# A change to a kernel

A Trainium2 kernel in Tile. Each change is traced through the code before it is run; then its result is given, and at the end why.

## The inputs

From the reference program:

~~~python
kernel_name = 'mk_cond_resid_d4_seqx_r4_9c0c0f'
~~~

The reference program's inputs, by name, type and shape:

~~~text
x: float32 [32, 64, 512]
itok_B_1_198: int32 [32]
itok_B_0_3: int32 [32]
itok_B_0_6: int32 [32]
itok_Bx257_0_4111: int32 [32, 257]
itok_B_37_3939: int32 [32]
L0_cond_weights: float32 [200, 64, 64]
L1_cond_W_base: float32 [512, 512]
L1_cond_Wt: float32 [512, 512]
L1_cond_A: float32 [4, 16, 512]
L1_cond_B_w: float32 [4, 512, 16]
L1_cond_Wp: float32 [512, 512]
L1_cond_scaling: float32 [4]
L2_cond_W: float32 [512, 512]
L2_cond_A: float32 [8, 16, 512]
L2_cond_Bm: float32 [8, 512, 16]
L2_cond_scalings: float32 [8]
L3_cond_Wq: float32 [512, 512]
L3_cond_Wk: float32 [256, 512]
L3_cond_Wv: float32 [256, 512]
L3_cond_Wo: float32 [512, 512]
L3_cond_q_norm_scale: float32 [64]
L3_cond_k_norm_scale: float32 [64]
L3_cond_k_blocks: float32 [4112, 4, 16, 64]
L3_cond_v_blocks: float32 [4112, 4, 16, 64]
~~~

## The kernel

This version passes the check below. Parts that the changes do not touch are left out, as marked.

~~~python
from contextlib import ExitStack
import concourse.bass as bass
import concourse.tile as tile
from concourse import mybir
from concourse._compat import with_exitstack
from concourse.masks import make_identity
F32 = mybir.dt.float32
I32 = mybir.dt.int32
AF = mybir.ActivationFunctionType
ALU = mybir.AluOpType
AX = mybir.AxisListType
PSUM = bass.MemoryType.PSUM
DRAM = bass.MemoryType.DRAM
B, T, D = 32, 64, 512
P = 128
NT = B * T // P
NC = D // P
H, G, HD = 8, 4, 64
BLOCK, NBLK, WINDOW = 16, 257, 256
WBLK = 21
WPOS = WBLK * BLOCK
KC = WPOS // 3
ENT = 5
E1, R1, E2, R2 = 4, 16, 8, 16
KV1, KVB = 3, 8
SCALE = 256.0**-0.5
EPS = 1e-6
BIG = 1e30
ROUND = 12582912.0
TWO_PI = 6.283185307179586
PI_1, PI_2, PI_3 = 6.28125, 0.0019350051879882812, 3.0199159819567e-07
PI_MAX = 3.1415925
@with_exitstack
def cond_resid_kernel(
    ctx: ExitStack,
    tc: tile.TileContext,
    x: bass.AP,
# ... lines 38 to 57 left out
    kns: bass.AP,
    cache: bass.AP,
    invf: bass.AP,
    out: bass.AP,
):
    nc = tc.nc
    ctx.enter_context(
        tc.manual_schedule(
            engines={mybir.EngineType.PE, mybir.EngineType.Pool, mybir.EngineType.SP}
# ... lines 67 to 72 left out
    const = ctx.enter_context(tc.tile_pool(name="const", bufs=1))
    wts = ctx.enter_context(tc.tile_pool(name="wts", bufs=1))
    keep = ctx.enter_context(tc.tile_pool(name="keep", bufs=1))
    dram = ctx.enter_context(tc.tile_pool(name="dram", bufs=1, space=DRAM))
    phase = ExitStack()
    lin = phase.enter_context(tc.tile_pool(name="lin", bufs=1))
    xs = phase.enter_context(tc.tile_pool(name="xs", bufs=2))
    ps_stack = ExitStack()
    ps_mm = ps_stack.enter_context(tc.tile_pool(name="ps_mm", bufs=8, space=PSUM))
    def far_side(stack, name, bufs):
        pool = tc.tile_pool(name=name, bufs=bufs, side="right", reuse_waits="tile")
        return stack.enter_context(pool)
    kvp = far_side(ctx, "kvp", KV1)
    newkv = dram.tile([B * T, 2 * G * HD], F32, name="newkv")
    windows = {b: dram.tile([KC, 6 * G * HD], F32, name=f"window{b}") for b in range(KV1, B)}
    ranked = dram.tile([E1 * R1 + E2 * R2, D], F32, name="ranked")
    def bank(name):
        return ps_mm.tile([P, 512], F32, tag="mm", name=name)
    cond_i = const.tile([P, B], I32, name="cond_i")
    kv_i = const.tile([P, B], I32, name="kv_i")
    kvq_i = const.tile([P, 1], I32, name="kvq_i")
    N1 = E1 * R1
    NG, GT = 4, 512
    PER = GT // P
    w0g = [lin.tile([P, PER, HD], F32, name=f"w0g{n}") for n in range(NG)]
    wds = [lin.tile([P, PER, P], F32, name=f"wd{n}") for n in range(2)]
    wq_s = wts.tile([P, NC, D], F32, name="wq_s")
    wkv_s = wts.tile([P, NC, D], F32, tag="kvo", name="wkv_s")
    prep_stack = ExitStack()
    prep = prep_stack.enter_context(tc.tile_pool(name="prep", bufs=1))
    NF = HD // 2
    ang = prep.tile([P, NT, NF], F32, name="ang")
    turns = prep.tile([P, NT * NF], F32, name="turns")
    red = prep.tile([P, NT * NF], F32, name="red")
    wbT_s = prep.tile([P, NC, D], F32, name="wbT_s")
    wb_s = prep.tile([P, NC, D], F32, name="wb_s")
    w2_s = prep.tile([P, NC, D], F32, name="w2_s")
    a2_s = prep.tile([P, NC, P], F32, name="a2_s")
    a1_s = prep.tile([P, NC, 2, N1], F32, name="a1_s")
    wt_s = prep.tile([P, NC, D], F32, name="wt_s")
    b1_s = prep.tile([P, NC, N1], F32, name="b1_s")
    wp_s = prep.tile([P, NC, D], F32, name="wp_s")
    iv = prep.tile([P, HD // 2], F32, name="iv")
    tab_i = prep.tile([P, NBLK], I32, name="tab_i")
    x0s = {}
    def load_rows(t, src, eng):
        eng.dma_start(t, src.rearrange("(c p) n -> p c n", p=P))
    def load_x(i):
        x0s[i] = xs.tile([P, D], F32, tag="x0", name=f"x0_{i}", bufs=6)
        nc.sync.dma_start(x0s[i], x[i * P : (i + 1) * P, :])
    part_i = const.tile([P, 1], I32, name="part_i")
    nc.gpsimd.iota(part_i, [[0, 1]], base=0, channel_multiplier=1)
    def part(op, by, name):
        ti = const.tile([P, 1], I32, name=name + "_i")
        nc.vector.tensor_scalar(ti, part_i, by, None, op0=op)
        tf = const.tile([P, 1], F32, name=name)
        nc.vector.tensor_copy(tf, ti)
        return tf
    t_p = part(ALU.bitwise_and, T - 1, "t_p")
    off_p = part(ALU.bitwise_and, BLOCK - 1, "off_p")
    e_p = part(ALU.logical_shift_right, 4, "e_p")
    q_p = part(ALU.logical_shift_right, 5, "q_p")
    eps_t = const.tile([P, 1], F32, name="eps_t")
    nc.vector.memset(eps_t, EPS * HD)
    seen = const.tile([P, 1], F32, name="seen")
    for c in range(NC):
        eng = nc.scalar if c % 2 else nc.sync
        eng.dma_start(wbT_s[:, c, :], wbT[c * P : (c + 1) * P, :])
    nc.sync.dma_start(cond_i, cond.partition_broadcast(P))
    nc.scalar.copy(seen, eps_t)
    for c in range(NC):
        nc.sync.dma_start(w2_s[:, c, :], w2T[c * P : (c + 1) * P, :])
    for q in range(4):
        nc.sync.dma_start(kvq_i[q * B : (q + 1) * B, :], kvlen.unsqueeze(1))
# ... lines 147 to 152 left out
    load_rows(a2_s, a2T, nc.sync)
    nc.sync.dma_start(iv, invf.partition_broadcast(P))
    adapters = []
    for name, idx, scal, ne in (("m_l1", idx1, scal1, E1), ("m_l2", idx2, scal2, E2)):
        ii = prep.tile([P, B], I32, name=name + "_i")
        nc.sync.dma_start(ii, idx.partition_broadcast(P))
        sb = prep.tile([P, ne], F32, name=name + "_s")
        nc.sync.dma_start(sb, scal.partition_broadcast(P))
        adapters.append((name, ne, ii, sb))
    for i in range(4):
        load_x(i)
    ident = const.tile([P, P], F32, name="ident")
    make_identity(nc, ident)
    for wd in wds:
        nc.gpsimd.memset(wd, 0.0)
    ones = const.tile([P, P], F32, name="ones")
    nc.vector.memset(ones, 1.0)
    cond_f = const.tile([P, B], F32, name="cond_f")
    nc.vector.tensor_copy(cond_f, cond_i)
    wrow = const.tile([P, NT], I32, name="wrow")
    for h in range(2):
        rows = slice(h * T, (h + 1) * T)
        mine = cond_f.rearrange("p (i h) -> p h i", h=2)[rows, h, :]
        nc.vector.tensor_scalar(
            wrow[rows, :], mine, float(T), t_p[rows, :], op0=ALU.mult, op1=ALU.add
        )
    def keep_given(w, c):
        diag = w[:, c, c * P : (c + 1) * P]
        nc.vector.tensor_tensor(diag, diag, ident, op=ALU.add)
    def product_T(f, w, name):
        pt = bank(name)
        for k in range(NC):
            nc.tensor.matmul(pt, lhsT=f(k), rhs=w[:, k, :], start=k == 0, stop=k == NC - 1)
        return pt
    for c in range(NC):
        keep_given(wbT_s, c)
    turned_w = [bank(f"pw_{k}") for k in range(NC)]
    for n in range(24):
        nc.tensor.transpose(turned_w[n % NC][:, :P], ident, ident)
    for ic in range(NC):
        for k in range(NC):
            nc.tensor.transpose(
                turned_w[k][:, ic * P : (ic + 1) * P], wbT_s[:, ic, k * P : (k + 1) * P], ident
            )
    for k in range(NC):
        copy = nc.scalar.copy if k % 2 else nc.vector.tensor_copy
        copy(wb_s[:, k, :], turned_w[k])
        keep_given(w2_s, k)
    def gather_w0(j):
        for n in range(PER):
            i = j * PER + n
            nc.gpsimd.indirect_dma_start(
                out=w0g[j][:, n, :],
                out_offset=None,
                in_=w0,
                in_offset=bass.IndirectOffsetOnAxis(ap=wrow[:, i : i + 1], axis=0),
            )
    WQ = WBLK // 3
    def iota_f(shape, pattern, base, mult, name, pool=prep):
        t = pool.tile(shape, F32, name=name)
        nc.gpsimd.iota(
            t, pattern, base=base, channel_multiplier=mult, allow_small_or_imprecise_dtypes=True
        )
        return t
    dist = iota_f([P, WPOS], [[-1, WPOS]], 0, 0, "dist", const)
    io_e = iota_f([P, R1], [[1, R1]], 0, 0, "io_e")
    io_slot = iota_f([P, NBLK], [[1, NBLK]], 0, 0, "io_slot")
    io_w = iota_f([P, WQ], [[1, WQ]], -WQ, 0, "io_w")
    ent_t = iota_f([KC, B, ENT], [[0, B], [BLOCK, ENT]], 0, 0, "ent_t")
    ent_base = iota_f([KC, B, ENT], [[T, B], [0, ENT]], 1, 0, "ent_base")
    sel = prep.tile([WQ, KC], F32, name="sel")
    nc.gpsimd.memset(sel, 1.0)
    nc.gpsimd.affine_select(
        sel, sel, [[1, KC]], ALU.is_ge, 0.0, base=0, channel_multiplier=-BLOCK
    )
    nc.gpsimd.affine_select(
        sel, sel, [[-1, KC]], ALU.is_ge, 0.0, base=BLOCK - 1, channel_multiplier=BLOCK
    )
    for j in range(2):
        gather_w0(j)
    for i in range(4, 6):
        load_x(i)
    nc.sync.dma_start(ranked[N1:, :], b2)
    def blocks_of(ki, n, name):
        p1 = const.tile([n, ki.shape[1]], I32, name=name + "_p1")
        nc.vector.tensor_scalar(p1, ki, 1, None, op0=ALU.add)
        nc.vector.tensor_scalar(p1, p1, 4, None, op0=ALU.arith_shift_right)
        ws = const.tile([n, ki.shape[1]], F32, name=name + "_ws")
        nc.vector.tensor_scalar(ws, p1, -float(BLOCK), 0.0, op0=ALU.add, op1=ALU.max)
        nc.vector.tensor_scalar(ws, ws, float(NBLK - WBLK), None, op0=ALU.min)
        s0i = const.tile([n, ki.shape[1]], I32, name=name + "_s0i")
        nc.vector.tensor_scalar(s0i, ki, 4, None, op0=ALU.arith_shift_right)
        s0 = const.tile([n, ki.shape[1]], F32, name=name + "_s0")
        nc.vector.tensor_copy(s0, s0i)
        return ws, s0
    wsc, s0c = blocks_of(kvq_i, P, "col")
    tab_f = prep.tile([P, NBLK], F32, name="tab_f")
    nc.vector.tensor_copy(tab_f, tab_i)
    first_q = const.tile([P, 1], F32, name="first_q")
    nc.vector.tensor_scalar(first_q, q_p, 0.0, None, op0=ALU.is_equal)
    origin = const.tile([P, 1], F32, name="origin")
    nc.vector.scalar_tensor_tensor(origin, s0c, float(WQ), wsc, op0=ALU.add, op1=ALU.subtract)
    nc.vector.scalar_tensor_tensor(origin, origin, first_q, wsc, op0=ALU.mult, op1=ALU.add)
    nc.vector.scalar_tensor_tensor(origin, q_p, float(WQ), origin, op0=ALU.mult, op1=ALU.add)
    want = prep.tile([P, WQ], F32, name="want")
    nc.vector.tensor_scalar(want, io_w, origin, None, op0=ALU.add)
    win = prep.tile([P, WQ], F32, name="win")
    hit = prep.tile([P, NBLK], F32, name="hit")
    for w in range(WQ):
        nc.vector.scalar_tensor_tensor(
            hit,
# ... lines 264 to 271 left out
    kv_f = const.tile([P, B], F32, name="kv_f")
    nc.vector.tensor_copy(kv_f, kv_i)
    pos = const.tile([P, NT], F32, name="pos")
    for h in range(2):
        rows = slice(h * T, (h + 1) * T)
        mine = kv_f.rearrange("p (i h) -> p h i", h=2)[rows, h, :]
        nc.vector.tensor_scalar(pos[rows, :], mine, t_p[rows, :], None, op0=ALU.add)
    nc.vector.tensor_scalar(dist, dist, t_p, None, op0=ALU.add)
    ws, s0 = blocks_of(kv_i, P, "row")
    kvmod = const.tile([P, B], F32, name="kvmod")
    nc.vector.scalar_tensor_tensor(kvmod, s0, -float(BLOCK), kv_f, op0=ALU.mult, op1=ALU.add)
    ncent = const.tile([P, B], F32, name="ncent")
    nc.vector.scalar_tensor_tensor(ncent, ws, -float(BLOCK), kv_f, op0=ALU.mult, op1=ALU.add)
    nc.vector.tensor_scalar(ncent, ncent, -(WINDOW - 1) / 2.0, None, op0=ALU.add)
    mm_s = lin.tile([P, NC, D], F32, name="mm_s")
    SETS, Q = B // 4, 4
    a_sel = lin.tile([P, NC, B, 2, R1], F32, name="a_sel")
    b_sel = {}
    m2T = prep.tile([P, D], F32, name="m2T")
    c12T = prep.tile([P, P], F32, name="c12T")
    p1 = prep.tile([N1, D], F32, name="p1")
    pbT = prep.tile([P, NC, N1], F32, name="pbT")
    nc.vector.memset(c12T, 0.0)
    winT = prep.tile([WQ, P], F32, name="winT")
    entd = prep.tile([B, B, ENT], F32, name="entd")
    def turn_win():
        pw = bank("pw")
        nc.tensor.transpose(pw[:WQ, :P], win, ident)
        nc.vector.tensor_copy(winT, pw[:WQ, :P])
        nc.vector.tensor_tensor(
            entd,
            ident[:B, :B].unsqueeze(2).to_broadcast([B, B, ENT]),
            win[:B, :ENT].unsqueeze(1).to_broadcast([B, B, ENT]),
            op=ALU.mult,
        )
    blk = const.tile([KC, 3 * B], F32, name="blk")
    old_row = const.tile([KC, 3 * B], I32, name="old_row")
    ent_blk = const.tile([KC, B * ENT], F32, name="ent_blk")
    def block_numbers():
        pb = bank("pb")
        nc.tensor.matmul(pb[:KC, : 3 * B], lhsT=sel, rhs=winT[:, B:], start=True, stop=True)
        nc.tensor.matmul(
            pb[:KC, 3 * B : 3 * B + B * ENT],
            lhsT=ones[:B, :KC],
            rhs=entd.rearrange("b c j -> b (c j)"),
            start=True,
            stop=True,
        )
        nc.vector.tensor_copy(blk, pb[:KC, : 3 * B])
        nc.vector.tensor_scalar(
            old_row, blk, float(BLOCK), off_p[:KC, :], op0=ALU.mult, op1=ALU.add
        )
        nc.vector.tensor_copy(ent_blk, pb[:KC, 3 * B : 3 * B + B * ENT])
    pms = [bank(f"pm_{ic}") for ic in range(NC)]
    for at in range(NC * NC):
        k, ic = divmod(at, NC)
        if at == 11:
            turn_win()
        if at == 14:
            block_numbers()
        nc.tensor.matmul(
            pms[ic],
            lhsT=wb_s[:, k, ic * P : (ic + 1) * P],
            rhs=w2_s[:, k, :],
            start=k == 0,
            stop=k == NC - 1,
        )
    for ic in range(NC):
        nc.scalar.copy(mm_s[:, ic, :], pms[ic])
    kvts, fetched = {}, []
    def gather_old(b):
        t = kvp.tile([KC, 3, 2 * G * HD], F32, tag="kvt", name=f"old_{b}")
        rows = const.tile([KC, 3], I32, name=f"at_{b}")
        nc.vector.tensor_copy(rows, old_row.rearrange("k (c b) -> k b c", c=3)[:, b, :])
        for c in range(3):
            nc.gpsimd.indirect_dma_start(
                out=t[:, c, :],
                out_offset=None,
                in_=cache,
                in_offset=bass.IndirectOffsetOnAxis(ap=rows[:, c : c + 1], axis=0),
            )
        for last in fetched:
            nc.sync.dma_start(windows[last], kvts[last].rearrange("k c n -> k (c n)"))
        fetched[:] = [b] if b >= KV1 else []
        kvts[b] = t
    old = list(range(B))[::-1]
    def gather_some(n):
        for _ in range(n):
            if old:
                gather_old(old.pop(0))
    gather_some(1)
    def product_64(f, w, dst, name):
        pt = bank(name)
        for k in (0, 2, 1, 3):
            h = k // 2 * N1
            nc.tensor.matmul(
                pt[h : h + N1, :], lhsT=f[:, k, :], rhs=w[:, k, :], start=k % 2 == 0, stop=k % 2 == 1
            )
        other = prep.tile([N1, D], F32, name=name + "_b")
        nc.scalar.copy(other, pt[N1:, :])
        return lambda: nc.vector.tensor_tensor(dst, pt[:N1, :], other, op=ALU.add)
    same_r = const.tile([P, R1], F32, name="same_r")
    nc.vector.tensor_scalar(same_r, io_e, off_p, None, op0=ALU.is_equal)
    at_i = const.tile([P, 1], I32, name="at_i")
    nc.vector.tensor_scalar(
        at_i, part_i, 4, E1 - 1, op0=ALU.logical_shift_right, op1=ALU.bitwise_and
    )
    e1_p = const.tile([P, 1], F32, name="e1_p")
    nc.vector.tensor_copy(e1_p, at_i)
    masks, index_f = [], []
    for (name, ne, ii, sb), ep in zip(adapters, (e1_p, e_p)):
        fi = prep.tile([P, B], F32, name=name + "_f")
        nc.vector.tensor_copy(fi, ii)
        index_f.append(fi)
        sx = prep.tile([P, ne], F32, name=name + "_x")
        sp = prep.tile([P, 1], F32, name=name + "_p")
# ... lines 388 to 396 left out
        m = prep.tile([P, B], F32, name=name)
        nc.vector.tensor_scalar(m, fi, ep, sp, op0=ALU.is_equal, op1=ALU.mult)
        masks.append(m)
    pick1 = prep.tile([P, B, R1], F32, name="pick1")
    pick2 = prep.tile([P, B, R1], F32, name="pick2")
# ... lines 402 to 408 left out
    m1T = prep.tile([P, D], F32, name="m1T")
# ... lines 410 to 412 left out
    pb1 = prep.tile([N1, D], F32, name="pb1")
    add_pb1 = product_64(b1_s, wp_s, pb1, "pb1p")
    xTs = {}
    def weights0(j):
        wd = wds[j % 2]
        for h in range(2):
            half = slice(h * T, (h + 1) * T)
            nc.vector.tensor_tensor(
                wd[half, :, half],
                w0g[j][half, :, :],
                ident[half, half].unsqueeze(1).to_broadcast([T, PER, T]),
                op=ALU.add,
            )
    def layer0(j):
        wd = wds[j % 2]
        t = xs.tile([P, NC, GT], F32, tag="xT", name=f"x1T_{j}", bufs=2)
        p0s = [bank(f"p0_{j}_{c}") for c in range(NC)]
        by_chunk = [(c, n) for c in range(NC) for n in range(PER)]
        for c, n in by_chunk if j else sorted(by_chunk, key=lambda at: at[1]):
            nc.tensor.matmul(
                p0s[c][:, n * P : (n + 1) * P],
                lhsT=x0s[j * PER + n][:, c * P : (c + 1) * P],
                rhs=wd[:, n, :],
                start=True,
                stop=True,
            )
        for c in range(NC):
            nc.scalar.copy(t[:, c, :], p0s[c])
        xTs[j] = t
    gather_some(1)
    weights0(0)
    weights0(1)
    add_pb1()
    pa2, pbs = bank("pa2"), bank("pbs")
    for k in range(NC):
        if k == NC - 1:
            for c in range(NC):
                nc.tensor.transpose(
                    pbs[:, c * N1 : (c + 1) * N1], pb1[:, c * P : (c + 1) * P], ident[:N1, :N1]
                )
            nc.scalar.copy(pbT, pbs[:, : NC * N1].rearrange("p (c n) -> p c n", c=NC))
        nc.tensor.matmul(
            pa2, lhsT=a2_s[:, k, :], rhs=wb_s[:, k, :], start=k == 0, stop=k == NC - 1
        )
    nc.scalar.copy(m2T, pa2)
    gather_some(1)
    trig = keep.tile([P, 2, NT, NF], F32, name="trig")
    nc.vector.tensor_tensor(
        ang,
        pos.unsqueeze(2).to_broadcast([P, NT, NF]),
        iv.unsqueeze(1).to_broadcast([P, NT, NF]),
        op=ALU.mult,
    )
    angf = ang.rearrange("p i f -> p (i f)")
    def turns_of(quarter):
        nc.vector.tensor_scalar(turns, angf, 1.0 / TWO_PI, quarter, op0=ALU.mult, op1=ALU.add)
        nc.vector.tensor_scalar(turns, turns, ROUND, None, op0=ALU.add)
        nc.vector.tensor_scalar(turns, turns, -ROUND, None, op0=ALU.add)
    def within_half(quarter):
        last = angf
        for part_of in (PI_1, PI_2, PI_3):
            nc.vector.scalar_tensor_tensor(
                red, turns, -part_of, last, op0=ALU.mult, op1=ALU.add
            )
            last = red
        nc.vector.tensor_scalar(red, red, quarter * TWO_PI, PI_MAX, op0=ALU.add, op1=ALU.min)
        nc.vector.tensor_scalar(red, red, -PI_MAX, None, op0=ALU.max)
    turns_of(0.25)
    within_half(0.25)
    gather_some(1)
    pc = bank("pc")
    for k in range(NC):
        nc.tensor.matmul(
            pc[:, :N1], lhsT=a2_s[:, k, :], rhs=pbT[:, k, :], start=k == 0, stop=k == NC - 1
        )
    nc.scalar.copy(c12T[:, N1:], pc[:, :N1])
    product_64(pbT, w2_s, p1, "p1p")()
    nc.sync.dma_start(ranked[:N1, :], p1)
    p12 = bank("p12")
    nc.tensor.matmul(
        p12, lhsT=c12T, rhs=pick2.rearrange("p b r -> p (b r)"), start=True, stop=True
    )
    nc.vector.tensor_tensor(
# ... lines 496 to 499 left out
    )
    layer0(0)
    for i in range(6, 10):
        load_x(i)
    load_rows(wkv_s, wkvT, nc.sync)
    load_rows(wq_s, wqT, nc.sync)
    gather_some(1)
    for half in range(2):
        chunks = range(2 * half, 2 * half + 2)
        picked = {(c, n): bank(f"psel_{c}_{n}") for c in chunks for n in range(2)}
        for c in chunks:
            nc.tensor.matmul(
                picked[c, 1],
                lhsT=m2T[:, c * P : (c + 1) * P],
                rhs=pick2.rearrange("p b r -> p (b r)"),
                start=True,
                stop=False,
            )
        for c in chunks:
            for n in range(2):
                rows = slice(n * N1, (n + 1) * N1)
                nc.tensor.matmul(
                    picked[c, n],
                    lhsT=m1T[rows, c * P : (c + 1) * P],
                    rhs=pick1[rows].rearrange("p b r -> p (b r)"),
                    start=n == 0,
                    stop=True,
                )
        for c in chunks:
            for n, copy in enumerate((nc.scalar.copy, nc.vector.tensor_copy)):
                copy(a_sel[:, c, :, n, :], picked[c, n].rearrange("p (b r) -> p b r", r=R1))
        gather_some(1)
    l_i = const.tile([P, 1], I32, name="l_i")
    nc.vector.tensor_scalar(
        l_i, part_i, 4, 1, op0=ALU.logical_shift_right, op1=ALU.bitwise_and
    )
    l_p = const.tile([P, 1], F32, name="l_p")
    nc.vector.tensor_copy(l_p, l_i)
    mine_e = const.tile([P, B], F32, name="mine_e")
    nc.vector.tensor_scalar(index_f[1], index_f[1], float(E1), None, op0=ALU.add)
    nc.vector.tensor_tensor(mine_e, index_f[1], index_f[0], op=ALU.subtract)
    nc.vector.scalar_tensor_tensor(
        mine_e, mine_e, l_p, index_f[0], op0=ALU.mult, op1=ALU.add
    )
    brow = const.tile([P, SETS], I32, name="brow")
    for q in range(Q):
        rows = slice(q * 2 * R1, (q + 1) * 2 * R1)
        nc.vector.tensor_scalar(
            brow[rows, :],
            mine_e.rearrange("p (s q) -> p q s", q=Q)[rows, q, :],
            float(R1),
            off_p[rows, :],
            op0=ALU.mult,
            op1=ALU.add,
        )
    own = const.tile([P, Q], F32, name="own")
    nc.vector.tensor_scalar(own, io_e[:, :Q], q_p, None, op0=ALU.is_equal)
    zs = {}
    def gather_ranked(j):
        b_sel[j] = xs.tile([P, 2, D], F32, tag="b_sel", name=f"b_sel_{j}")
        for n in range(2 * j, 2 * j + 2):
            nc.gpsimd.indirect_dma_start(
                out=b_sel[j][:, n % 2, :],
                out_offset=None,
                in_=ranked,
                in_offset=bass.IndirectOffsetOnAxis(ap=brow[:, n : n + 1], axis=0),
            )
    HT = GT // 2
    def ranks(j):
        pz = bank(f"z_{j}")
        for n in range(2):
            for c in range(NC):
                for h in range(2):
                    b = (n * 2 + h) * 2
                    nc.tensor.matmul(
                        pz[h * 4 * R1 : (h + 1) * 4 * R1, n * P : (n + 1) * P],
                        lhsT=a_sel[:, c, j * 2 * Q + b : j * 2 * Q + b + 2].rearrange(
                            "p b l r -> p (b l r)"
                        ),
                        rhs=xTs[j][:, c, b * T : (b + 2) * T],
                        start=c == 0,
                        stop=c == NC - 1,
                    )
        z = xs.tile([P, GT], F32, tag="z", name=f"zs_{j}", bufs=2)
        for n in range(2):
            nc.vector.tensor_tensor(
                z[:, n * HT : (n + 1) * HT].rearrange("p (h b t) -> p h b t", h=2, t=T),
                pz[:, n * P : (n + 1) * P]
                .rearrange("p (b t) -> p b t", t=T)
                .unsqueeze(1)
                .to_broadcast([P, 2, 2, T]),
                own.rearrange("p (h b) -> p h b", h=2).unsqueeze(3).to_broadcast([P, 2, 2, T]),
                op=ALU.mult,
            )
        zs[j] = z
    def layers12(j):
        into = x3p.tile([P, NC, GT], F32, name=f"x3T_{j}")
        pls = [bank(f"x3_{j}_{o}") for o in range(NC)]
        for o, pl in enumerate(pls):
            for c in range(NC):
                nc.tensor.matmul(
                    pl,
                    lhsT=mm_s[:, c, o * P : (o + 1) * P],
                    rhs=xTs[j][:, c, :],
                    start=c == 0,
                    stop=False,
                )
        for o, pl in enumerate(pls):
            for n in range(2):
                to = slice(n * HT, (n + 1) * HT)
                nc.tensor.matmul(
                    pl[:, to],
                    lhsT=b_sel[j][:, n, o * P : (o + 1) * P],
                    rhs=zs[j][:, to],
                    start=False,
                    stop=n == 1,
                )
            nc.scalar.copy(into[:, o, :], pl)
        xTs[j] = into
# ... lines 619 to 625 left out
    gains = const.tile([P, 2, 2, 2, NF], F32, name="gains")
    for n, (src, factor) in enumerate(((qns, -SCALE), (kns, 1.0))):
        g = prep.tile([P, HD], F32, name=f"g{n}")
        nc.sync.dma_start(g, src.partition_broadcast(P))
        nc.vector.tensor_scalar(g, g, 1.0, factor * HD**0.5, op0=ALU.add, op1=ALU.mult)
        nc.vector.tensor_copy(gains[:, n, 0], g.rearrange("p (s f) -> p s f", s=2))
        nc.vector.tensor_scalar(gains[:, n, 1, 0], g[:, NF:], -1.0, None, op0=ALU.mult)
        nc.vector.tensor_copy(gains[:, n, 1, 1], g[:, :NF])
    gather_ranked(0)
    gather_w0(2)
    gather_some(1)
    nc.vector.tensor_tensor(
        ent_t, ent_t, kvmod[:KC, :].unsqueeze(2).to_broadcast([KC, B, ENT]), op=ALU.subtract
    )
    nc.vector.tensor_scalar(ent_t, ent_t, off_p[:KC, :], None, op0=ALU.add)
    lim = const.tile([KC, B], F32, name="lim")
    nc.vector.tensor_scalar(
        lim, kv_f[:KC, :], -1.0, float(NBLK * BLOCK), op0=ALU.mult, op1=ALU.add
    )
    nc.vector.tensor_scalar(lim, lim, float(T), None, op0=ALU.min)
    ent_ok = prep.tile([KC, B, ENT], F32, name="ent_ok")
    nc.vector.tensor_tensor(
        ent_ok, ent_t, lim.unsqueeze(2).to_broadcast([KC, B, ENT]), op=ALU.is_lt
    )
    tf = ent_t.rearrange("p b j -> p (b j)")
    of = ent_ok.rearrange("p b j -> p (b j)")
    nc.vector.scalar_tensor_tensor(of, tf, 0.0, of, op0=ALU.is_ge, op1=ALU.mult)
    nc.vector.tensor_tensor(ent_t, ent_t, ent_base, op=ALU.add)
    ent_tok = const.tile([KC, B * ENT], F32, name="ent_tok")
    nc.vector.tensor_tensor(ent_tok, tf, of, op=ALU.mult)
    gather_some(1)
    gather_ranked(1)
    gather_w0(3)
    owner = const.tile([KC, 3 * B], F32, name="owner")
    new_row = const.tile([KC, 3 * B], I32, name="new_row")
    prep_stack.close()
    x3p = far_side(ctx, "x3p", 1)
    keepq = far_side(ctx, "keepq", 1)
    qw = far_side(ctx, "qw", 2)
    work_stack = ExitStack()
    work = far_side(work_stack, "work", 2)
    NOWN = 3 * B // NT
    def find_owners(i):
        m = work.tile([KC, NOWN, B * ENT], F32, tag="m", name=f"m_{i}", bufs=1)
        for n in range(NOWN):
            at = i * NOWN + n
            nc.vector.scalar_tensor_tensor(
                m[:, n, :],
                ent_blk,
                blk[:, at : at + 1],
                ent_tok,
                op0=ALU.is_equal,
                op1=ALU.mult,
            )
        nc.vector.tensor_reduce(owner[:, i * NOWN : (i + 1) * NOWN], m, axis=AX.X, op=ALU.max)
    tabs = {}
    def tables(j):
        for n in (1, 0):
            for i in range(j * PER, (j + 1) * PER):
                tabs[i, n] = qw.tile([P, 2, 2, NF], F32, tag=f"t{n}", name=f"t{n}_{i}", bufs=8)
                nc.vector.tensor_tensor(
                    tabs[i, n],
                    gains[:, n],
                    trig[:, :, i, :].unsqueeze(2).to_broadcast([P, 2, 2, NF]),
                    op=ALU.mult,
                )
    GW = G * HD
    qTs, qrs, nks = {}, {}, {}
    def tokens(i, c):
        return xTs[i // PER][:, c, (i % PER) * P : (i % PER + 1) * P]
    def turned_by(*args):
        for part_of in turning(*args):
            part_of()
    def turning(pool, src, nh, tab, dst, name):
        a = dst.rearrange("p (h d) -> p h d", d=HD)
        s3 = src.rearrange("p (h d) -> p h d", d=HD)
        r = pool.tile([P, nh, HD], F32, tag=f"rb{nh}", name=name, bufs=1)
        def cosines():
            nc.vector.tensor_tensor(
                a,
                s3,
                tab[:, 0].rearrange("p s f -> p (s f)").unsqueeze(1).to_broadcast([P, nh, HD]),
                op=ALU.mult,
            )
        def sines():
            for s in range(2):
                to = slice(s * NF, (s + 1) * NF)
                of = slice((1 - s) * NF, (2 - s) * NF)
                nc.vector.tensor_tensor(
                    r[:, :, to],
                    s3[:, :, of],
                    tab[:, 1, s, :].unsqueeze(1).to_broadcast([P, nh, NF]),
                    op=ALU.mult,
                )
        def both_of():
            nc.vector.tensor_tensor(a, a, r, op=ALU.add)
        return sines, cosines, both_of
    def sums(dst, ssum):
        nc.vector.tensor_reduce(
            ssum, dst.rearrange("p (h d) -> p h d", d=HD), axis=AX.X, op=ALU.add
        )
    def rooted(ssum):
        nc.scalar.activation(ssum, ssum, AF.Sqrt, bias=eps_t)
        nc.vector.reciprocal(ssum, ssum)
    def scaled(dst, rstd, nh):
        a = dst.rearrange("p (h d) -> p h d", d=HD)
        nc.vector.tensor_tensor(
            a, a, rstd.unsqueeze(2).to_broadcast([P, nh, HD]), op=ALU.mult
        )
    def keys_values(i, ssum):
        pkv = bank(f"pkv_{i}")
        for c in range(NC):
            nc.tensor.matmul(
                pkv, lhsT=tokens(i, c), rhs=wkv_s[:, c, :], start=c == 0, stop=c == NC - 1
            )
        nk = nks[i] = work.tile([P, 2 * GW], F32, tag="nk", name=f"nk_{i}", bufs=4)
        nc.scalar.activation(nk[:, :GW], pkv[:, :GW], AF.Square)
        sums(nk[:, :GW], ssum)
        nc.scalar.copy(nk[:, GW:], pkv[:, GW:])
        turned_by(work, pkv[:, :GW], G, tabs[i, 1], nk[:, :GW], f"kb_{i}")
    def put_keys(i):
        nc.sync.dma_start(newkv[i * P : (i + 1) * P, :], nks[i])
    def squares(dst, src):
        nc.scalar.activation(dst, src, AF.Square)
    def raw_queries(i, pq, kept=squares):
        for c in range(NC):
            nc.tensor.matmul(
                pq, lhsT=tokens(i, c), rhs=wq_s[:, c, :], start=c == 0, stop=c == NC - 1
            )
        qr = qrs[i] = qw.tile([P, D], F32, tag="qr", name=f"qr_{i}", bufs=4)
        kept(qr, pq)
    def queries(i, pq, ssum):
        raw_queries(i, pq)
        sums(qrs[i], ssum)
        turned_by(qw, pq, H, tabs[i, 0], qrs[i], f"qb_{i}")
    def sums_of(i, n, name):
        return qw.tile([P, n], F32, tag=f"ss{n}", name=f"{name}_{i}", bufs=3)
    def turn_queries(i, pt):
        pt = pt.rearrange("p (c t) -> p c t", c=NC)
        for c in range(NC):
            nc.tensor.transpose(pt[:, c, :], qrs[i][:, c * P : (c + 1) * P], ident)
        qTs[i] = keepq.tile([P, 2, 2, 2, T], F32, tag="qT", name=f"qT_{i}", bufs=NT - PER)
        for gp in range(2):
            nc.scalar.copy(
                qTs[i][:, gp].rearrange("p b h t -> p h b t"),
                pt[:, 2 * gp : 2 * gp + 2, :].rearrange("p h (b t) -> p h b t", b=2),
            )
    def turn_back(i):
        turn_queries(i, bank(f"qT_ps_{i}"))
    def both(i, stores):
        ss = sums_of(i, G + H, "ss")
        keys_values(i, ss[:, :G])
        queries(i, bank(f"pq_{i}"), ss[:, G:])
        if i - 2 in qrs and i - 2 not in qTs:
            turn_back(i - 2)
        rooted(ss)
        scaled(nks[i][:, :GW], ss[:, :G], G)
        scaled(qrs[i], ss[:, G:], H)
        put_keys(i)
        gather_some(stores)
    for i in range(10, 14):
        load_x(i)
    layers12(0)
    tables(0)
    gather_some(1)
    for i in range(3):
        find_owners(i)
    gather_some(1)
    ranks(1)
    weights0(2)
    weights0(3)
    gather_some(1)
    gather_ranked(2)
    tables(1)
    for i in range(3, 6):
        find_owners(i)
    gather_some(1)
    layers12(1)
    both(0, 1)
    gather_ranked(3)
    both(1, 1)
    both(2, 1)
    both(3, 2)
    layer0(2)
    for i in range(14, 16):
        load_x(i)
    both(4, 1)
    both(5, 1)
    both(6, 1)
    both(7, 2)
    ranks(2)
    turn_back(6)
    for i in range(6, 11):
        find_owners(i)
        if i % 2 == 0:
            gather_some(1)
    layer0(3)
    layers12(2)
    turn_back(7)
    ranks(3)
    for i in range(11, 16):
        find_owners(i)
        if i % 2:
            gather_some(1)
    none = const.tile([KC, 3 * B], F32, name="none")
    nc.vector.tensor_scalar(none, owner, 0.0, 2.0 * B * T, op0=ALU.is_equal, op1=ALU.mult)
    nc.vector.scalar_tensor_tensor(new_row, owner, -1.0, none, op0=ALU.add, op1=ALU.add)
    gather_some(1)
    tables(2)
    gather_some(1)
    tables(3)
    layers12(3)
    phase.close()
    def pool_of(name, bufs, **more):
        return ctx.enter_context(tc.tile_pool(name=name, bufs=bufs, reuse_waits="tile", **more))
    kvp2 = pool_of("kvp2", KVB - KV1)
    def load_old(b):
        pool = kvp if b % KVB < KV1 else kvp2
        kvts[b] = pool.tile([KC, 3, 2 * G * HD], F32, tag="kvt", name=f"kvt_{b}")
        nc.sync.dma_start(kvts[b].rearrange("k c n -> k (c n)"), windows[b])
    for i in range(8, 11):
        load_old(i - 8 + KV1)
        both(i, 1)
    for i in (6, 7):
        load_old(i)
    for i in range(11, NT):
        ss = sums_of(i, G, "kss")
        keys_values(i, ss)
        if i == 11:
# ... lines 855 to 859 left out
        put_keys(i)
    work_stack.close()
    wo_s = wts.tile([P, NC, D], F32, tag="kvo", name="wo_s")
    load_rows(wo_s, woT, nc.sync)
    def new_rows(b):
        rows = [new_row[:, c * B + b : c * B + b + 1] for c in range(3)]
        if b < KVB:
            now = const.tile([KC, 3], I32, name=f"now_{b}")
            nc.vector.tensor_copy(now, new_row.rearrange("k (c b) -> k b c", c=3)[:, b, :])
            rows = [now[:, c : c + 1] for c in range(3)]
        for c in range(3):
            nc.gpsimd.indirect_dma_start(
                out=kvts[b][:, c, :],
                out_offset=None,
                in_=newkv,
                in_offset=bass.IndirectOffsetOnAxis(ap=rows[c], axis=0),
                bounds_check=B * T - 1,
                oob_is_err=False,
            )
    att = pool_of("att", 2)
    rstds = {}
    def late_queries(i, pq):
        raw_queries(i, pq, nc.vector.tensor_copy)
        sq = qw.tile([P, D], F32, tag=f"rb{H}", name=f"sq_{i}", bufs=1)
        nc.scalar.activation(sq, pq, AF.Square)
        rstds[i] = att.tile([P, H], F32, tag="late", name=f"late_{i}", bufs=PER)
        return lambda: sums(sq, rstds[i])
# ... lines 887 to 898 left out
    ps_stack.close()
    ps_s = pool_of("ps_s", 3, space=PSUM)
    ps_t = pool_of("ps_t", 3, space=PSUM)
    ps_v = pool_of("ps_v", 1, space=PSUM)
    ps_f = pool_of("ps_f", 1, space=PSUM)
    kTs, mks, oTs, fars = {}, {}, {}, {}
    def mask_of(b):
        far = att.tile([P, WPOS], F32, tag="far", name=f"far_{b}", bufs=2)
        nc.scalar.activation(far, dist, AF.Square, bias=ncent[:, b : b + 1])
        fars[b] = far
    def mask_in(b):
        far = fars.pop(b)
        mk = att.tile([P, WPOS], F32, tag="mk", name=f"mk_{b}", bufs=2)
        nc.vector.tensor_scalar(mk, far, WINDOW * WINDOW / 4.0, BIG, op0=ALU.is_gt, op1=ALU.mult)
        mks[b] = mk
    def keys_of(b, gp):
        if gp == 0:
            kTs[b] = att.tile([P, 2, WPOS], F32, tag="kT", name=f"kT_{b}", bufs=3)
        pk = ps_t.tile([P, 512], F32, tag="tr", name=f"pk_{b}_{gp}")
        for c in range(3):
            nc.tensor.transpose(
                pk[:, c * KC : (c + 1) * KC],
                kvts[b][:, c, gp * P : (gp + 1) * P],
                ident[:KC, :KC],
            )
        nc.scalar.copy(kTs[b][:, gp, :], pk[:, :WPOS])
    def scores_of(b, gp):
        pss, both = [], []
        tot = att.tile([P, 2], F32, tag="tot", name=f"tot_{b}_{gp}", bufs=4)
        for g2 in range(2):
            rows = slice(g2 * HD, (g2 + 1) * HD)
            ps = ps_s.tile([P, 512], F32, tag="s", name=f"ps_{b}_{gp}_{g2}")
# ... lines 931 to 938 left out
        for g2, ps in enumerate(pss):
            s = att.tile([P, WPOS], F32, tag="s", name=f"s_{b}_{gp}_{g2}", bufs=9)
            low = att.tile([P, 1], F32, tag="low", name=f"low_{b}_{gp}_{g2}", bufs=8)
# ... lines 942 to 955 left out
        return both, tot
    def finish(both, tot):
        nc.vector.reciprocal(tot, tot)
        nc.vector.tensor_scalar(both[0], both[0], tot[:, 0:1], None, op0=ALU.mult)
        nc.scalar.mul(both[1], both[1], tot[:, 1:2])
        return both
    def turned(b, gp, both):
        pTs = []
        for g2, s in enumerate(both):
            pp = ps_t.tile([P, 512], F32, tag="tr", name=f"pp_{b}_{gp}_{g2}")
            for c in range(3):
                nc.tensor.transpose(
                    pp[:KC, c * P : (c + 1) * P], s[:, c * KC : (c + 1) * KC], ident
                )
            pT = att.tile([KC, 3, P], F32, tag="pT", name=f"pT_{b}_{gp}_{g2}", bufs=8)
            nc.vector.tensor_copy(pT.rearrange("k c q -> k (c q)"), pp[:KC, : 3 * P])
            pTs.append(pT)
        return pTs
    def values_of(b, pTs):
        po = ps_v.tile([P, 2, P], F32, tag="o", name=f"po_{b}")
# ... lines 976 to 986 left out
        if b % 2 == 0:
            oTs[b // 2] = att.tile([P, 2, 2, 2, T], F32, tag="oT", name=f"oT_{b // 2}", bufs=2)
# ... lines 989 to 993 left out
    def project(i, pfs):
        y = att.tile([P, D], F32, tag="y", name=f"y_{i}", bufs=2)
        n = D // len(pfs)
        for at, pf in enumerate(pfs):
# ... lines 998 to 1018 left out
    N = len(steps)
    ss, pTs = {}, {}
    for n in range(-5, N + 3):
# ... lines 1022 to 1025 left out
        if n == -5:
            late_queries(14, ps_v.tile([P, D], F32, tag="o", name="pq_14"))()
# ... lines 1028 to 1031 left out
        if n == -4:
            last_sums = late_queries(15, ps_f.tile([P, D], F32, tag="f", name="pq_15"))
        if n in (11, 19, 27, 35):
            i = NT - PER + n // 8 - 1
            turn_queries(i, ps_f.tile([P, D], F32, tag="f", name=f"qT_ps_{i}"))
# ... lines 1037 to 1040 left out
        if n % 4 == 1 and 0 <= (n - 5) // 4 < NT:
# ... lines 1042 to 1045 left out
            pfs = [ps_f.tile([P, D], F32, tag="f", name=f"pf_{i}")]
            if i == NT - 1:
                pfs.append(ps_v.tile([P, D], F32, tag="o", name="pf_end"))
# ... lines 1049 to 1071 left out
    def flat(v, *shape):
        return np.ascontiguousarray(v).reshape(shape)
    wq = a["L3_cond_Wq"].reshape(2, 2, 2, HD, D).transpose(0, 2, 1, 3, 4).reshape(D, D)
    wo = a["L3_cond_Wo"].reshape(D, 2, 2, 2, HD).transpose(1, 3, 2, 4, 0)
    cache = np.stack([a["L3_cond_k_blocks"], a["L3_cond_v_blocks"]], axis=2)
# ... lines 1077 to 1104 left out
def kernel(**inputs):
# ... lines 1106 to 1110 left out
    for name, a in _laid_out({k: np.asarray(v) for k, v in inputs.items()}).items():
        a = np.ascontiguousarray(a)
        arrays[f"in_{name}"] = a
        args.append(
            nc.dram_tensor(f"in_{name}", a.shape, mybir.dt.from_np(a.dtype), kind="ExternalInput").ap()
        )
    args.append(nc.dram_tensor("out_0", (B * T, D), F32, kind="ExternalOutput").ap())
# ... lines 1118 to 1122 left out
~~~

## The check

Each version is built for the chip and then run in the instruction-level simulator with its race detector on. The run must end, and the outputs must be finite and agree with the reference within bounds. A version can fail by a data race, a semaphore race, a deadlock, NaN or inf, wrong values, a read of memory that it has not written, or a refusal by the build. The simulator fills memory that was never written with NaN and refuses most reads of bytes that still belong to an earlier tile. Tile gives a tile its slot at its first write; tiles of one tag take their slots in the order in which the code first writes them, while other ready work may be reordered; a deadlock over slots is found when the kernel is built.

## Change 1, to the kernel above

~~~diff
--- before.py
+++ after.py
@@ -82,9 +82,9 @@
     def far_side(stack, name, bufs):
         pool = tc.tile_pool(name=name, bufs=bufs, side="right", reuse_waits="tile")
         return stack.enter_context(pool)
-    kvp = far_side(ctx, "kvp", KV1)
     newkv = dram.tile([B * T, 2 * G * HD], F32, name="newkv")
-    windows = {b: dram.tile([KC, 6 * G * HD], F32, name=f"window{b}") for b in range(KV1, B)}
+    WQ = WBLK // 3
+    windows = dram.tile([3 * B, WQ, BLOCK * 2 * G * HD], F32, name="windows")
     ranked = dram.tile([E1 * R1 + E2 * R2, D], F32, name="ranked")
     def bank(name):
         return ps_mm.tile([P, 512], F32, tag="mm", name=name)
@@ -207,7 +207,6 @@
                 in_=w0,
                 in_offset=bass.IndirectOffsetOnAxis(ap=wrow[:, i : i + 1], axis=0),
             )
-    WQ = WBLK // 3
     def iota_f(shape, pattern, base, mult, name, pool=prep):
         t = pool.tile(shape, F32, name=name)
         nc.gpsimd.iota(
@@ -304,8 +303,8 @@
             win[:B, :ENT].unsqueeze(1).to_broadcast([B, B, ENT]),
             op=ALU.mult,
         )
+    third = const.tile([3 * B, WQ], F32, name="third")
     blk = const.tile([KC, 3 * B], F32, name="blk")
-    old_row = const.tile([KC, 3 * B], I32, name="old_row")
     ent_blk = const.tile([KC, B * ENT], F32, name="ent_blk")
     def block_numbers():
         pb = bank("pb")
@@ -317,10 +316,12 @@
             start=True,
             stop=True,
         )
+        at = 3 * B + B * ENT
+        nc.tensor.matmul(
+            pb[: 3 * B, at : at + WQ], lhsT=winT[:, B:], rhs=ident[:WQ, :WQ], start=True, stop=True
+        )
+        nc.vector.tensor_copy(third, pb[: 3 * B, at : at + WQ])
         nc.vector.tensor_copy(blk, pb[:KC, : 3 * B])
-        nc.vector.tensor_scalar(
-            old_row, blk, float(BLOCK), off_p[:KC, :], op0=ALU.mult, op1=ALU.add
-        )
         nc.vector.tensor_copy(ent_blk, pb[:KC, 3 * B : 3 * B + B * ENT])
     pms = [bank(f"pm_{ic}") for ic in range(NC)]
     for at in range(NC * NC):
@@ -339,27 +340,30 @@
     for ic in range(NC):
         nc.scalar.copy(mm_s[:, ic, :], pms[ic])
     kvts, fetched = {}, []
-    def gather_old(b):
-        t = kvp.tile([KC, 3, 2 * G * HD], F32, tag="kvt", name=f"old_{b}")
-        rows = const.tile([KC, 3], I32, name=f"at_{b}")
-        nc.vector.tensor_copy(rows, old_row.rearrange("k (c b) -> k b c", c=3)[:, b, :])
-        for c in range(3):
-            nc.gpsimd.indirect_dma_start(
-                out=t[:, c, :],
-                out_offset=None,
-                in_=cache,
-                in_offset=bass.IndirectOffsetOnAxis(ap=rows[:, c : c + 1], axis=0),
-            )
-        for last in fetched:
-            nc.sync.dma_start(windows[last], kvts[last].rearrange("k c n -> k (c n)"))
-        fetched[:] = [b] if b >= KV1 else []
-        kvts[b] = t
-    old = list(range(B))[::-1]
+    PARTS = 4
+    PART = BLOCK * 2 * G * HD // PARTS
+    parts = cache.rearrange("(n o) d -> n (o d)", o=BLOCK // PARTS)
+    def gather_old(w, h):
+        t = oldp.tile([3 * B, PART], F32, tag="old", name=f"old_{w}_{h}", bufs=2)
+        at = const.tile([3 * B, 1], I32, name=f"at_{w}_{h}")
+        nc.vector.tensor_scalar(at, third[:, w : w + 1], float(PARTS), float(h), op0=ALU.mult, op1=ALU.add)
+        nc.gpsimd.indirect_dma_start(
+            out=t,
+            out_offset=None,
+            in_=parts,
+            in_offset=bass.IndirectOffsetOnAxis(ap=at, axis=0),
+        )
+        put_fetched()
+        fetched.append((t, w, h))
+    def put_fetched():
+        for t, w, h in fetched:
+            nc.sync.dma_start(windows[:, w, h * PART : (h + 1) * PART], t)
+        fetched.clear()
+    old = [(w, h) for w in range(WQ) for h in range(PARTS)]
     def gather_some(n):
         for _ in range(n):
             if old:
-                gather_old(old.pop(0))
-    gather_some(1)
+                gather_old(*old.pop(0))
     def product_64(f, w, dst, name):
         pt = bank(name)
         for k in (0, 2, 1, 3):
@@ -439,7 +443,6 @@
         for c in range(NC):
             nc.scalar.copy(t[:, c, :], p0s[c])
         xTs[j] = t
-    gather_some(1)
     weights0(0)
     weights0(1)
     add_pb1()
@@ -455,7 +458,6 @@
             pa2, lhsT=a2_s[:, k, :], rhs=wb_s[:, k, :], start=k == 0, stop=k == NC - 1
         )
     nc.scalar.copy(m2T, pa2)
-    gather_some(1)
     trig = keep.tile([P, 2, NT, NF], F32, name="trig")
     nc.vector.tensor_tensor(
         ang,
@@ -479,7 +481,6 @@
         nc.vector.tensor_scalar(red, red, -PI_MAX, None, op0=ALU.max)
     turns_of(0.25)
     within_half(0.25)
-    gather_some(1)
     pc = bank("pc")
     for k in range(NC):
         nc.tensor.matmul(
@@ -503,7 +504,6 @@
         load_x(i)
     load_rows(wkv_s, wkvT, nc.sync)
     load_rows(wq_s, wqT, nc.sync)
-    gather_some(1)
     for half in range(2):
         chunks = range(2 * half, 2 * half + 2)
         picked = {(c, n): bank(f"psel_{c}_{n}") for c in chunks for n in range(2)}
@@ -528,7 +528,6 @@
         for c in chunks:
             for n, copy in enumerate((nc.scalar.copy, nc.vector.tensor_copy)):
                 copy(a_sel[:, c, :, n, :], picked[c, n].rearrange("p (b r) -> p b r", r=R1))
-        gather_some(1)
     l_i = const.tile([P, 1], I32, name="l_i")
     nc.vector.tensor_scalar(
         l_i, part_i, 4, 1, op0=ALU.logical_shift_right, op1=ALU.bitwise_and
@@ -633,7 +632,6 @@
         nc.vector.tensor_copy(gains[:, n, 1, 1], g[:, :NF])
     gather_ranked(0)
     gather_w0(2)
-    gather_some(1)
     nc.vector.tensor_tensor(
         ent_t, ent_t, kvmod[:KC, :].unsqueeze(2).to_broadcast([KC, B, ENT]), op=ALU.subtract
     )
@@ -653,7 +651,6 @@
     nc.vector.tensor_tensor(ent_t, ent_t, ent_base, op=ALU.add)
     ent_tok = const.tile([KC, B * ENT], F32, name="ent_tok")
     nc.vector.tensor_tensor(ent_tok, tf, of, op=ALU.mult)
-    gather_some(1)
     gather_ranked(1)
     gather_w0(3)
     owner = const.tile([KC, 3 * B], F32, name="owner")
@@ -664,6 +661,7 @@
     qw = far_side(ctx, "qw", 2)
     work_stack = ExitStack()
     work = far_side(work_stack, "work", 2)
+    oldp = far_side(work_stack, "oldp", 2)
     NOWN = 3 * B // NT
     def find_owners(i):
         m = work.tile([KC, NOWN, B * ENT], F32, tag="m", name=f"m_{i}", bufs=1)
@@ -787,14 +785,11 @@
         load_x(i)
     layers12(0)
     tables(0)
-    gather_some(1)
     for i in range(3):
         find_owners(i)
-    gather_some(1)
     ranks(1)
     weights0(2)
     weights0(3)
-    gather_some(1)
     gather_ranked(2)
     tables(1)
     for i in range(3, 6):
@@ -803,49 +798,51 @@
     layers12(1)
     both(0, 1)
     gather_ranked(3)
-    both(1, 1)
+    both(1, 0)
     both(2, 1)
-    both(3, 2)
+    both(3, 0)
     layer0(2)
     for i in range(14, 16):
         load_x(i)
     both(4, 1)
-    both(5, 1)
+    both(5, 0)
     both(6, 1)
-    both(7, 2)
+    both(7, 0)
     ranks(2)
     turn_back(6)
     for i in range(6, 11):
         find_owners(i)
-        if i % 2 == 0:
-            gather_some(1)
+    gather_some(1)
     layer0(3)
     layers12(2)
     turn_back(7)
     ranks(3)
     for i in range(11, 16):
         find_owners(i)
-        if i % 2:
-            gather_some(1)
+    gather_some(1)
     none = const.tile([KC, 3 * B], F32, name="none")
     nc.vector.tensor_scalar(none, owner, 0.0, 2.0 * B * T, op0=ALU.is_equal, op1=ALU.mult)
     nc.vector.scalar_tensor_tensor(new_row, owner, -1.0, none, op0=ALU.add, op1=ALU.add)
-    gather_some(1)
     tables(2)
-    gather_some(1)
     tables(3)
     layers12(3)
     phase.close()
     def pool_of(name, bufs, **more):
         return ctx.enter_context(tc.tile_pool(name=name, bufs=bufs, reuse_waits="tile", **more))
-    kvp2 = pool_of("kvp2", KVB - KV1)
+    kvp = pool_of("kvp", KVB)
     def load_old(b):
-        pool = kvp if b % KVB < KV1 else kvp2
-        kvts[b] = pool.tile([KC, 3, 2 * G * HD], F32, tag="kvt", name=f"kvt_{b}")
-        nc.sync.dma_start(kvts[b].rearrange("k c n -> k (c n)"), windows[b])
+        kvts[b] = kvp.tile([KC, 3, 2 * G * HD], F32, tag="kvt", name=f"kvt_{b}")
+        nc.sync.dma_start(
+            kvts[b],
+            windows.rearrange("(q b) w (o d) -> b q (w o) d", q=3, o=BLOCK)[b].rearrange(
+                "q k d -> k q d"
+            ),
+        )
+    for i in range(KV1):
+        load_old(i)
     for i in range(8, 11):
         load_old(i - 8 + KV1)
-        both(i, 1)
+        both(i, 0)
     for i in (6, 7):
         load_old(i)
     for i in range(11, NT):
~~~

### Trace

1. The hunks, in the diff's order.
- 82: right-side `kvp` goes. `windows` becomes one DRAM tile `[3 * B, WQ, BLOCK * 2 * G * HD]` = [96, 7, 8192], and `WQ` moves up.
- 207: the old `WQ` line goes.
- 304: `third` [96, 7] F32 is added and `old_row` goes.
- 317: a matmul into bank `pb` and a copy to `third` are added; the `old_row` computation goes.
- 339: `gather_old(w, h)`, `put_fetched` and a new `old` list are added. One `gather_some(1)` goes.
- 439 to 653: eight more gather sites go (one is inside a two-trip loop).
- 664: pool `oldp` is added on `work_stack`.
- 787: three `gather_some(1)` go.
- 803: `stores` arguments change, loop gathers become single ones, and `kvp` has 8 slots on the left. `load_old` reads `windows` through a rearrange, with three more loads.

2. New matmul. `lhsT=winT[:, B:]` is [7, 96] and `rhs=ident[:WQ, :WQ]` is [7, 7], both in SBUF from partition 0, giving [96, 7]. `at` = 96 + 160 = 256, so columns 256 to 262 of a 512-column bank. Does its `start=True` damage the two earlier results in `pb`? The Trainium skill's PSUM page says that a first matmul clears bits over the bank, not data. Each of the three groups is a single matmul with disjoint columns, so no partial sum is lost. `winT` is written in `turn_win()` at `at == 11`, before `block_numbers()` at 14. The vector copy reads PSUM and writes SBUF, which is legal. Closed.

3. Gather index. `third[q*32+b, w]` is `win[32+q*32+b, w]`, a block number. The index is block*4 + h in I32. `parts` groups `BLOCK // PARTS` = 4 cache rows; the row width 512 is implied by the former gather into `t[:, c, :]`. One row of `parts` is 2048 elements, which equals `PART` = 16*512/4. `t` is [96, 2048], so the shapes agree.

4. Does the DRAM layout match the readback? The store puts part h at `h * PART` of block w, so block w holds 16 rows of 512 in order. `load_old` makes `b q (w o) d`; w steps 8192 and o steps 512 with count 16, so (w o) merges to 112 rows. Selecting b and turning it to `k q d` gives [112, 3, 512], the shape of `kvts[b]`. Row k is block k//16, which is what `sel` encodes for `blk`. The layout is right.

5. Space. `oldp` takes 2 * 8192 B = 16 KiB per partition, against 3 * 6 KiB = 18 KiB for the former right-side `kvp`, so the main phase shrinks. After `phase.close()`, `kvp` takes 48 KiB where `lin` and `xs` were. Of those, `lin` held at least 32 KiB (a_sel 16, mm_s 8, w0g 4, wds 4) and `xs` about 40 KiB (x0 12, xT 16, b_sel 8, z 4). The 48 KiB fits there while `oldp` stays open.

6. Slots of tag `old`, two of them. Gather 1 writes slot 0. Gather 2 writes slot 1, then `put_fetched()` stores tile 1. Gather 3 reuses slot 0 after that store, which was already issued on the sync queue. The wait has a producer earlier in the code, so there is no slot cycle. In the printed calls tag `kvt` receives b = 0, 1, 2, then 3, 4, 5, then 6, 7: eight first writes in eight slots. No deadlock shows there.

7. Is `oldp` bound before the first use? The remaining printed call sites all follow the `find_owners` loop over 3 to 5, well after `oldp = far_side(work_stack, "oldp", 2)`. Bound in time.

8. Who writes every byte of `windows`? The list is `[(w, h) for w in range(WQ) for h in range(PARTS)]`: 7 * 4 = 28 entries. `gather_some(n)` pops n entries, one gather each. Printed calls left: the untouched `gather_some(1)` after `find_owners(3..5)` gives 1. `both(0, 1)`, `both(2, 1)`, `both(4, 1)` and `both(6, 1)` give 4. The odd ones pass 0. The two single calls after the owner loops give 2. `both(i, 0)` for 8 to 10 gives 0. The total is 7.

9. Trips by hand: call 1 pops (0,0), call 2 (0,1), call 4 (0,3), call 5 (1,0), call 7 (1,2). Twenty-one entries stay in `old`, so blocks w = 2 to 6 and part (1,3) are never gathered. The count 7 equals `WQ`, as if each call moved one whole block, but each call moves only a quarter.

10. Does anything flush the remainder? `put_fetched()` is called only inside `gather_old`, after the new gather is issued. So the seventh tile (1,2) is fetched and never stored. Six stores reach `windows`: (0,0) to (0,3), (1,0) and (1,1).

11. Could left-out lines supply the rest? Those lines are the same before and after the change, and `put_fetched` is a new name, so none of them calls it. Even with all 28 entries popped, the last tile would have no store: `gather_some` skips once `old` is empty. The finding thus does not rest on the count alone.

12. Who reads those bytes? `for i in range(KV1): load_old(i)` reads `windows[...][0]` over all q, all (w o) rows and all d. For b = 0, rows k = 32 to 111 (w = 2 to 6) were never written, nor was the second half of w = 1 (k = 24 to 31). No other printed line writes `windows`. `new_rows` later overwrites only rows whose new token index lies in bounds, in SBUF, after the load; it cannot precede the DRAM read. On every schedule, the first `load_old(0)` reads unwritten DRAM.

13. Race on `windows`: stores and loads are on one tracked tile, and Tile derives the semaphores for overlapping accesses. Bytes without a writer get no wait because nothing exists to wait for.

14. Weighing. The gather index, PSUM packing, layout, space and slots come out sound. The certain fault is the incomplete fill of `windows`: 7 of 28 gathers, 6 of 28 stores, then a full read. Its first form is a read of never-written memory at the first loads; NaN spreading into scores would be the consequence. The forecast is a failure by that read, with a NaN report as the nearest alternative.

Verdict before the run: it reads memory that it has not written, or goes out of bounds (chance of passing: 3 in 100).

### Result

The version produced NaN or inf.

~~~text
NonfiniteError: windows_80 has 135168 nan elements, 78.57142857142857%
~~~

## Trying a fix

Steps 8 to 10 found this. One `load_old` reads 3 * 7 * 8192 = 172032 elements of `windows`; the message's 135168 NaN are 22 parts of 3 * 2048, or 22/28 = 78.57 %, matching six stores. The repair supplies all 28 gathers and the last store.

~~~diff
--- before.py
+++ after.py
@@ -362,5 +362,5 @@
     old = [(w, h) for w in range(WQ) for h in range(PARTS)]
     def gather_some(n):
-        for _ in range(n):
+        for _ in range(n * PARTS):
             if old:
                 gather_old(*old.pop(0))
@@ -821,4 +821,5 @@
         find_owners(i)
     gather_some(1)
+    put_fetched()
     none = const.tile([KC, 3 * B], F32, name="none")
     nc.vector.tensor_scalar(none, owner, 0.0, 2.0 * B * T, op0=ALU.is_equal, op1=ALU.mult)
~~~

Seven printed calls now pop 7 * 4 = 28 entries, and `put_fetched()` stores the last tile before any load. Both `old` slots still recycle after stores issued earlier in the code, so no slot cycle appears. The 21 further `at` tiles add little space, fewer index tiles in all than before the change. The remaining risk is a wrong value or race that the NaN hid; the layout argument of steps 3 and 4 makes that unlikely. Chance of passing: 86 in 100.

The patched version passed the check.

The run confirms the count and the final store: all 28 parts reach `windows` before `load_old` reads it. The patch cures the fault. It keeps the quarter-block pieces and the two slots of the change: each `gather_some(1)` now issues up to four gathers, and a gather still waits for the store of the tile that held its slot. The two hunks were not tested apart, and the patched version was not run on a chip.

## Why change 1 failed

The check supplies the deciding rule: memory that was never written holds NaN. Before the change, the printed calls asked for 34 gathers against 32 entries, and the order ended with b = 2, 1, 0, which stay in `kvts` and need no store; gathering b = 2 stored window 3, the last one needed. On a chip (not run) nothing in the code writes those cache rows, so attention would use leftover bytes: harm.

The trace in hindsight. Steps 8 to 12 decided it, and the run bears out their count. Step 1 is false in "eight more gather sites go (one is inside a two-trip loop)": the hunks from 439 to 653 remove seven sites, which make eight calls because the loop one runs twice. Nothing rested on it. Step 14 and the verdict took the wrong form of failure: the run reports NaN, which step 14 held only as the nearest alternative. Step 11 reasoned about left-out lines; the exact share in the message, and the patched version's pass, agree with it. Its point that popping all entries still leaves the last tile without a store is why the patched version also adds `put_fetched()`.

To carry over. When a change splits a transfer into smaller pieces and stores each piece one call late, count the calls against the new number of pieces and find the line that stores the last one before the buffer is read.
